# A change to a kernel

A Trainium2 kernel in raw Bass. Each change is traced through the code before it is run; then its result is given, and at the end why.

## The inputs

From the reference program:

~~~python
kernel_name = 'mk_gnn_preln_d4_gnn_r16_d17c29'
~~~

The reference program's inputs, by name, type and shape:

~~~text
x: float32 [6250, 256]
src: int32 [106250]
dst: int32 [106250]
edge_type_8: int32 [106250]
L0_gnn_Wq: float32 [256, 256]
L0_gnn_bq: float32 [256]
L0_gnn_Wk: float32 [256, 256]
L0_gnn_bk: float32 [256]
L0_gnn_Wv: float32 [256, 256]
L0_gnn_bv: float32 [256]
L1_gnn_W_in: float32 [256, 256]
L1_gnn_b_in: float32 [256]
L1_gnn_W_out: float32 [256, 256]
L1_gnn_b_out: float32 [256]
L1_gnn_W_ih: float32 [768, 512]
L1_gnn_b_ih: float32 [768]
L1_gnn_W_hh: float32 [768, 256]
L1_gnn_b_hh: float32 [768]
L2_gnn_weight: float32 [8, 256, 256]
L2_gnn_sl_w: float32 [256, 256]
L2_gnn_sl_b: float32 [256]
L3_gnn_W: float32 [256, 256]
L3_gnn_att_src: float32 [8, 32]
L3_gnn_att_dst: float32 [8, 32]
L3_gnn_bias: float32 [256]
L3_gnn_gamma: float32 [256]
L3_gnn_beta: float32 [256]
~~~

## The kernel

This version passes the check below. Parts that the changes do not touch are left out, as marked.

~~~python
from contextlib import ExitStack
import numpy as np
import concourse.bass as bass
from concourse import mybir
F32, I32, U8, BF16 = mybir.dt.float32, mybir.dt.int32, mybir.dt.uint8, mybir.dt.bfloat16
ALU, ACT, AX = mybir.AluOpType, mybir.ActivationFunctionType, mybir.AxisListType
DVE = mybir.EngineType.DVE
PE = mybir.EngineType.PE
P = 128
N, D, HEADS, DH, RELS, EDGES = 6250, 256, 8, 32, 8, 106250
TILES = 50
NP = TILES * P
COLS = 16 * -(-EDGES // (16 * P))
SLOTS = 880
GROUP = 8
RING = 16
HELD = 3 * GROUP
ITERS = SLOTS // RING
ACCW = D + HEADS
KHW = D + 1
SUMW = ACCW + HEADS
# ... lines 22 to 27 left out
assert P * COLS + (TILES - 1) * (P - 1) < (SLOTS + 1) * P and SLOTS % RING == 0 and 3 * SLOTS % HELD == 0
# ... lines 29 to 45 left out
    def wait(self, n=None):
# ... lines 47 to 53 left out
def build(nc, ctx, a, out):
    def sb(name, shape, dt=F32):
        return ctx.enter_context(nc.sbuf_tensor(name, shape, dt))
    def sem(name):
        return ctx.enter_context(nc.semaphore(name))
    def dram(name, shape, dt=F32):
        return nc.dram_tensor(name, shape, dt).ap()
# ... lines 61 to 66 left out
    def tile_rows(table, t, width=None):
        return table[bass.ds(t * P, P), :] if width is None else table[bass.ds(t * P, P), 0:width]
# ... lines 69 to 79 left out
    rows = sb("rows", [P, RING, ROW])
    oh = sb("oh", [P, 2, GROUP, P])
# ... lines 82 to 106 left out
    psum = ctx.enter_context(nc.psum_tensor("psum", [P, 8, 512], F32))
    stage = sem("stage")
    ring = [sem(f"ring{b}") for b in range(RING)]
# ... lines 110 to 168 left out
    def const_sync(sp):
        for to, name in ((u_dst, "dst"), (u_src, "src"), (u_typ, "typ")):
            sp.dma_start(to, a[name].rearrange("p c -> (p c)").rearrange("(r k) -> r k", k=KEYS)).then_inc(loaded, 16)
# ... lines 172 to 175 left out
    def const_gpsimd(pool):
        g = nc.gpsimd
        for b in range(RING):
            pool.dma_start(oh[:, 0, b, 0:8] if b < GROUP else oh[:, 1, b - GROUP, 0:8],
# ... lines 180 to 191 left out
        for b in range(RING):
# ... lines 193 to 212 left out
    def merge(c, to, of, d, flip=False, hi=None):
        v = nc.vector
        lo, hi = blocks(of, d)[:, :, 0], blocks(of, d)[:, :, 1] if hi is None else hi
        to_lo, to_hi = blocks(to, d)[:, :, 0], blocks(to, d)[:, :, 1]
# ... lines 217 to 339 left out
    def reload_sync(sp):
        sp.wait_ge(flags_set, 1)
        for to, of in ((breaks_on, on16), (breaks_back, back16)):
            sp.dma_start(to.rearrange("(g s) e -> g s e", s=GROUP), of).then_inc(flags_out, 16)
# ... lines 344 to 410 left out
    def carve(*shape, part=P, of=flat):
        size = int(np.prod(shape))
        at = place[0]
        place[0] += 2 * size
        assert place[0] <= of.shape[1]
# ... lines 416 to 429 left out
        def both(i, final=False):
# ... lines 431 to 475 left out
    def project(to, p, w, width, at, size, bias=None):
        for k in range(2):
            mm = nc.tensor.matmul(to, ht[p][:, k * P:(k + 1) * P], w[:, k * width + at:k * width + at + size],
                                  start=k == 0, stop=bias is None and k == 1)
        if bias is not None:
            mm = nc.tensor.matmul(to, ones16, bias, start=False, stop=True)
        return mm
    def load_weights(sp, *pairs):
        for to, of in pairs:
            sp.dma_start(to, of).then_inc(weights_sem, 16)
# ... lines 486 to 490 left out
    def l0_sync(sp):
# ... lines 492 to 495 left out
        def store_hots(first, to):
            for g in range(first, to):
# ... lines 498 to 541 left out
            for g in made[1 if t + 1 < TILES else 0:]:
                hot(g)
            dve.wait_ge(proj_ps, now(t // 2, t % 2))
            nc.vector.tensor_copy(kh3[:, t:t + 1, 0:D].rearrange("p a f -> p (a f)"),
                                  psum[:, 4 + t % 2, 0:D]).then_inc(dve_evac, 1)
    def l0_scalar(act):
        def prepare(i, p):
            root(act, i, p)
            turned_relu(act, i, p)
        def step(i, p, ni, np_):
            if ni is not None:
                prepare(ni, np_)
            act.wait_ge(qv_ps, now(i, p))
            act.wait_ge(out_a[p], 16 * (i + 1))
            nc.scalar.mul(qv[p][:, 0:D], psum[:, 2 + p, 0:D], scale_q)
            nc.scalar.copy(heads_of(qv[p][:, D:]), by_head(psum[:, 2 + p, D:2 * D])).then_inc(a_ready, 1)
        for p in range(2):
            nc.scalar.copy(ends_of(qv[p][:, D:]), ones[:, 0:HEADS])
        prepare(0, 0)
        tile_loop(act, 0, step)
    def l0_tensor(pe):
        def step(i, p, ni, np_):
            pe.wait_ge(ht_ready, now(i, p))
            pe.wait_ge(a_ready, prev(i, p))
            project(psum[:, 2 + p, :], p, wts, W0, 0, 2 * D, brow[:, 0:2 * D]).then_inc(qv_ps, 1)
            if ni is not None:
                turn(pe, ni, np_)
            pe.wait_ge(dve_evac, prev(i, p))
            project(psum[:, 4 + p, 0:D], p, wts, W0, 2 * D, D, brow[:, 2 * D:3 * D]).then_inc(proj_ps, 1)
        pe.wait_ge(weights_sem, 16)
        turn(pe, 0, 0)
        tile_loop(pe, 0, step)
    HOTS = 6
    hot_made, hots_out = sem("hot_made"), [sem(f"hots_out{b}") for b in range(HOTS)]
    oht_flat = oht[:, :, :, :].rearrange("p h g e -> p (h g e)")
    hot_at = [oh[:, b // 2, 4 * (b % 2):4 * (b % 2) + 4].rearrange("p g e -> p (g e)") for b in range(4)]
    hot_buf = [ap.bitcast(BF16) for ap in (*hot_at, oht_flat[:, W0:W0 + 512], oht_flat[:, W0 + 512:W0 + 1024])]
    stage_of(sync=l0_sync, vector=l0_vector, scalar=l0_scalar, tensor=l0_tensor)
    oh_ready, agg_done, acc_done = sem("oh_ready"), sem("agg_done"), sem("acc_done")
    def gather(pool, j, b, table, width, index):
        pool.wait_ge(agg_done, prev(j, b, RING))
        nc.gpsimd.indirect_dma_start(rows[:, b, 0:width], None, table,
                                     bass.IndirectOffsetOnAxis(index, 0)).then_inc(ring[b], 16)
    more_ring = [sem(f"more_ring{b}") for b in range(HELD - RING)]
    AT_ONCE = 4
    def row_landed(m):
        use, b = divmod(m, HELD)
        return (ring[b], landed(ITERS + use)) if b < RING else (more_ring[b - RING], 16 * (use + 1))
    def held_rows(width):
        return flat[:, 0:HELD * width].rearrange("p (r w) -> p r w", w=width)
    def gather_ahead(pool, m, to, table, index):
        if m >= HELD and m % AT_ONCE == 0:
            pool.wait_ge(agg_done, RING + SLOTS + m - HELD + AT_ONCE)
        nc.gpsimd.indirect_dma_start(to, None, table,
                                     bass.IndirectOffsetOnAxis(index, 0)).then_inc(row_landed(m)[0], 16)
    def slot_tiles(engine, s0, count=RING, of=tile_i):
        _, tiles = nc.values_load_multi_w_load_instructions(
            of[0:1, bass.ds(s0, count)], engines=[engine], min_val=0, max_val=TILES - 1,
            skip_runtime_bounds_check_because="a minimum with TILES - 1 made them")
        return tiles
    def slot_places(engine, s0, count, of, start, each):
        _, places = nc.values_load_multi_w_load_instructions(
            of[0:1, bass.ds(s0, count)], engines=[engine], min_val=start, max_val=start + 4 * (TILES - 1) * each,
            skip_runtime_bounds_check_because="a minimum with TILES - 1 made the tiles that they are made of")
        return [p.with_bounds(min_val=start, max_val=start + 4 * (TILES - 1) * each, guaranteed_mod_val=start % 4,
                              out_of_modulus=4) - start for p in places]
    def acc_places(s0, count):
        return slot_places(DVE, s0, count, acc_at_i, ACC_AT, SUMW)
    def at_place(table, place, width):
        return table[:, :].bitcast(U8)[:, bass.ds(place, 4 * width)].bitcast(F32)
    def one_hots(dve, j, s0, h, to=oh, local=dl):
        if to is oh:
            dve.wait_ge(agg_done, prev(j, h * GROUP + GROUP - 1, RING))
        nc.vector.tensor_tensor(
            to[:, h], iota_row[:, :].unsqueeze(1).to_broadcast([P, GROUP, P]),
            local[:, bass.ds(s0 + h * GROUP, GROUP)].unsqueeze(2).to_broadcast([P, GROUP, P]),
# ... lines 618 to 630 stand in the diff
    score_ready, score_ps = sem("score_ready"), sem("score_ps")
    alpha_ready = sem("alpha_ready")
    weight_ready, msg_ready, mark_ready = sem("weight_ready"), sem("msg_ready"), sem("mark_ready")
    row_ps, bound_ps, diff_ps, fall_ps = sem("row_ps"), sem("bound_ps"), sem("diff_ps"), sem("fall_ps")
    within_ready, bound_ready, across_ready = sem("within_ready"), sem("bound_ready"), sem("across_ready")
    begun, group_in = sem("begun"), [sem(f"group_in{h}") for h in range(2)]
    GH = GROUP * HEADS
    def keep_warm(bank, count):
        busy = ident[:, :].bitcast(BF16).unsqueeze(1).to_broadcast([P, 2, 2 * P])
        for _ in range(count):
            nc.tensor.matmul(bank, ones[:, :].bitcast(BF16)[:, 0:P], busy, start=True, stop=True)
    def dot_attention():
        banks = (1, 5, 6, 7)
        groups = [(j, h) for j in range(ITERS) for h in range(2)]
        vat = D
        dot_at = [0]
        def place_of(size, part=P, count=2):
            at = dot_at[0]
            dot_at[0] += count * size
            assert dot_at[0] <= 4000
            return [wts[0:part, at + k * size:at + (k + 1) * size] for k in range(count)]
        LINK = 2 * GROUP
        oh16 = [b.bitcast(BF16).rearrange("p (g e) -> p g e", e=P) for b in place_of(GROUP * P // 2)]
        breaks16 = [b.bitcast(BF16) for b in place_of(P // 2 + 1)]
        padded = place_of(3 * GH)
        score = [b[:, GH:2 * GH] for b in padded]
        within, across = place_of(P), place_of(P)
        running = place_of(P, part=GH)
        link = place_of(HEADS * LINK + 1, part=1)
        onward, bound = place_of(HEADS * LINK, part=1), place_of(HEADS * LINK, part=1)
        first_link = place_of(1, part=1)
        inherited, alpha = place_of(HEADS, part=1), place_of(HEADS)
        ident16 = place_of(P // 2, count=1)[0].bitcast(BF16)
        flipped, paired = place_of(P, count=2)
        negated = place_of(GH, count=1)[0]
        ps_turn = psum[:, 0, :].bitcast(BF16)
        ps_pair = lambda q: psum[:, 2 + q % 2, :]
        ps_score = psum[:, 4, 0:P]
        ps_diff = psum[:, 4, P:P + GH]
        ps_row = psum[0:1, 4, 2 * P:3 * P]
        ps_bound, ps_fall = psum[0:GH, 4, 400:402], psum[:, 0, 0:HEADS]
        def by_link(ap):
            return ap.rearrange("p (h q) -> p h q", q=LINK)
        def at(g):
            return groups[g] if g < len(groups) else None
        def slot(j, h):
            return j * RING + h * GROUP
        def nth(j, h):
            return 2 * j + h + 1
        def group_rows(h):
            return rows[:, h * GROUP:(h + 1) * GROUP, :]
        def value_heads(h):
            return group_rows(h)[:, :, vat:vat + ACCW].rearrange("p s (h d) -> p s h d", d=HW)
        def on_gpsimd(pool):
            for j in range(ITERS):
                for b in range(RING):
                    s = j * RING + b
                    gather(pool, j, b, qv_tab, ROW, src_i[:, s:s + 1])
        def on_sync(sp):
            for j, h in groups:
                g = nth(j, h) - 1
                if j > 0:
                    sp.wait_ge(oht_ps, now(j - 1, h))
                    sp.wait_ge(wide_ready, nth(j - 1, h))
                sp.dma_start(oh16[h].rearrange("p g e -> p (g e)"),
                             hots[g * P:(g + 1) * P, :]).then_inc(group_in[h], 16)
                if j > 0:
                    sp.wait_ge(across_ready, nth(j - 1, h))
                for k, of in enumerate((breaks_on, breaks_back)):
                    sp.dma_start(breaks16[h][k * GH:(k + 1) * GH, 0:P], of[g * GROUP:(g + 1) * GROUP, :].unsqueeze(0)
                                 .to_broadcast([HEADS, GROUP, P])).then_inc(group_in[h], 16)
        def turn_hot(pe, j, h):
            pe.wait_ge(group_in[h], 48 * (j + 1))
            pe.wait_ge(oht_sb, now(j, h - 1))
            for b in range(GROUP):
# ... lines 706 to 721 left out
        def keep_busy(pe, j, h, q, count):
            pe.wait_ge(pair_used, now(j, 4 * h + q, 8))
            keep_warm(ps_pair(q), count)
# ... lines 725 to 736 left out
        def fall_of_node(pe, j, h):
            pe.wait_ge(wide_ready, nth(j, h))
            pe.wait_ge(oht_sb, min(now(j, h + 1), now(ITERS - 1, 1)))
            node = oh[0:1, h, 0]
            nc.tensor.matmul(ps_fall, node, by_link(bound[h])[:, :, 0], start=True, stop=False)
            nc.tensor.matmul(ps_fall, node, inherited[h], start=False, stop=True).then_inc(fall_ps, 1)
        def sums_of(pe, j, h, slots):
            pe.wait_ge(wide_ready, nth(j, h))
            for s in slots:
                if s % 2 == 0:
                    pe.wait_ge(msg_ready, now(j, 4 * h + s // 2, 8))
                aggregate(pe, j, h * GROUP + s, rows[:, h * GROUP + s, vat:vat + ACCW], banks)
# ... lines 749 to 794 left out
        def widen(act, j, h):
            act.wait_ge(group_in[h], 48 * (j + 1))
            act.wait_ge(agg_done, prev(j, h * GROUP + GROUP - 1, RING))
            nc.scalar.copy(oh[:, h].rearrange("p g e -> p (g e)"),
# ... lines 799 to 873 left out
        def lower_sums(dve, c, j, h, place):
            dve.wait_ge(alpha_ready, now(j, h))
            dve.wait_ge(acc_done, now(j, h * GROUP - 1, RING))
# ... lines 877 to 885 left out
        def add(dve, j, h, s, places):
            accumulate(dve, j, h * GROUP + s, places[s], ACCW, banks)
# ... lines 888 to 902 left out
        def on_vector(dve):
# ... lines 904 to 946 left out
            dve.wait_ge(acc_done, now(ITERS - 1, RING - 1, RING))
        stage_of(sync=on_sync, gpsimd=on_gpsimd, tensor=on_tensor, scalar=on_scalar, vector=on_vector)
    edge_ps, top_ps = sem("edge_ps"), sem("top_ps")
    def edge_attention():
        THIRDS = HELD // GROUP
        groups = range(SLOTS // GROUP)
        banks = (1, 3, 5, 6, 7)
        before, slots_before = len(groups), 4 * SLOTS
        edge_at = [0]
        def place_of(size, part=P, count=2):
            at = edge_at[0]
            edge_at[0] += count * size
            assert edge_at[0] <= wts.shape[1]
# ... lines 960 to 988 left out
        def summed(n):
            return RING + slots_before + n + 1
# ... lines 991 to 1055 left out
        def fall_of_node(pe, g):
            pe.wait_ge(wide_ready, nth(g))
            pe.wait_ge(oht_sb, done(min(g + 1, groups[-1])))
            node = oh[0:1, g % 2, 0]
# ... lines 1060 to 1068 left out
        def sums_of(pe, g, slots):
            pe.wait_ge(wide_ready, nth(g))
            for s in slots:
# ... lines 1072 to 1074 left out
                pe.wait_ge(acc_done, summed(n - len(banks)))
                nc.tensor.matmul(psum[:, banks[n % len(banks)], 0:SUMW], oh[:, g % 2, s], held(n),
                                 start=True, stop=True).then_inc(agg_done, 1)
        def keep_busy(count):
            keep_warm(psum[:, 2, :], count)
# ... lines 1080 to 1123 left out
        def widen(act, g):
# ... lines 1125 to 1127 left out
            nc.scalar.copy(oh[:, g % 2].rearrange("p g e -> p (g e)"),
# ... lines 1129 to 1201 left out
        def lower_sums(dve, c, g, place):
            dve.wait_ge(alpha_ready, done(g))
            dve.wait_ge(acc_done, summed(g * GROUP - 1))
# ... lines 1205 to 1214 left out
        def add(dve, g, s, places):
            n = g * GROUP + s
            dve.wait_ge(agg_done, summed(n))
            dve.wait_ge(acc_done, summed(n - 1))
            to = at_place(acc, places[s], SUMW)
            nc.vector.tensor_tensor(to, to, psum[:, banks[n % len(banks)], 0:SUMW], ALU.add).then_inc(acc_done, 1)
# ... lines 1221 to 1235 left out
        def on_vector(dve):
# ... lines 1237 to 1243 left out
            for g in groups:
                more = g + 1 in groups
                if g % 2 == 0:
                    places = acc_places(g * GROUP, RING)
# ... lines 1248 to 1271 left out
            dve.wait_ge(acc_done, summed(SLOTS - 1))
# ... lines 1273 to 1275 left out
    x1b = [row for _ in range(2) for row in carve(D)]
    x1_out = hots_out[0:4]
    def uses_of(k, before, buffers=4):
# ... lines 1279 to 1531 left out
            yield "turn", (2 * m + 1, at)
            for _ in range(3):
                yield None
            dve.wait_ge(upper_kept, n + 2)
            merge(c, keys[1 - at], ps_cols(1), KEYS // 2, hi=upper(1, KEYS // 2))
            at = 1 - at
            for d in (1 << b for b in reversed(range(FIRST_K - 1))):
                yield None
                merge(c, keys[1 - at], keys[at], d)
                at = 1 - at
        assert at == SORTED
        dve.sem_inc(cols_ready, 1)
        yield "slots", 0
        for _ in range(3):
            yield None
        dve.wait_ge(slots_turned, 2)
        c.then(v.tensor_copy(slot_f.rearrange("p (g s) -> p g s", s=GROUP), by_slot(0)))
        yield None
        c.step(v.tensor_scalar(out_src_i, slot_i, (1 << NODE_BIT) - 1, None, ALU.bitwise_and))
        c.step(v.tensor_scalar(tile1_s, slot_i, TILE_BIT, None, ALU.logical_shift_right))
        yield None
        c.then(v.tensor_scalar(local_i, slot_i, NODE_BIT, 255, ALU.logical_shift_right, ALU.bitwise_and))
        c.step(v.tensor_copy(out_dl, local_i))
        c.then(v.tensor_scalar(out_at_i, tile1_s[64:65, :], -1.0, float(TILES - 1), ALU.add, ALU.min))
        c.then(v.tensor_scalar(out_at_i, out_at_i, 4.0 * KHW, float(KH_AT), ALU.mult, ALU.add))
        yield None
        for k in range(5):
            c.step(v.memset(kh3[:, 10 * k:10 * (k + 1), :], 0.0))
            yield None
        c.wait()
        dve.sem_inc(by_source, 1)
    part_tab = dram("part_tab", [NP, 4 * D])
    l1_rows = held_rows(KHW + 3)
    spare = flat[:, HELD * (KHW + 3):HELD * (KHW + 3) + 8 * D].rearrange("p (c f) -> p c f", f=D)
    g_h = wts[:, 0:D]
    g_turned = [spare[:, 2 * p:2 * p + 2] for p in range(2)]
    g_part = [spare[:, 4:8], parts[:, :].rearrange("p (c f) -> p c f", f=D)]
    marks6 = small[:, 28:40].rearrange("p (q c) -> p q c", q=2)
    g_max = small[:, 40:42]
    marks_row = [wts[0:6, 2272 + 64 * p:2272 + 64 * (p + 1)].bitcast(BF16) for p in range(2)]
    h_in, part_out = [sem("h_in0"), sem("h_in1")], [sem("part_out0"), sem("part_out1")]
    half_ready, half_ps, half_sb = sem("half_ready"), sem("half_ps"), sem("half_sb")
    part_ps, part_sb = sem("part_ps"), sem("part_sb")
    EACH = SLOTS // TILES
    W2 = RELS * D + D
    w2_rows, b2_rows = acc[:, 0:2 * W2], acc[:, 2 * W2 + 2 * RELS * D:2 * W2 + 2 * RELS * D + D]
    hwb = [acc[:, 2 * W2 + p * RELS * D:2 * W2 + (p + 1) * RELS * D] for p in range(2)]
    xsb = [acc[:, 2 * W2 + 2 * RELS * D + (1 + p) * D:2 * W2 + 2 * RELS * D + (2 + p) * D] for p in range(2)]
    att_in = sem("att_in")
    def l1_sync(sp):
        for to, name in ((u_src, "src"), (u_dst, "dst")):
            sp.dma_start(to, a[name].rearrange("p c -> (p c)").rearrange("(r k) -> r k", k=KEYS)).then_inc(ends_in, 16)
        sp.wait_ge(pads_ready, 2)
        sp.dma_start(keys_i[0][EROWS:P, :], pads.rearrange("r b j -> r (b j)")).then_inc(pads_in, 16)
        sp.wait_ge(pads_in, 32)
        def load(t):
            if t > 0:
                sp.wait_ge(half_ps, t)
            sp.dma_start(g_h, tile_rows(h1_tab, t)).then_inc(h_in[t % 2], 16)
        sp.wait_ge(by_source, 1)
        load(0)
        for t in range(TILES):
            if t + 1 < TILES:
                load(t + 1)
            sp.wait_ge(part_sb, t + 1)
            sp.dma_start(tile_rows(part_tab, t).rearrange("p (c f) -> p c f", f=D), g_part[t % 2]).then_inc(
                part_out[t % 2], 16)
        load_weights(sp, (w2_rows.rearrange("p (k n) -> p k n", k=2), kmajor(a["w2"], 2)),
                     (b2_rows, a["b2"].to_broadcast([P, D])))
        for p in range(2):
            sp.wait_ge(part_out[p], 16 * TI)
    def l1_gpsimd(pool):
        pool.wait_ge(ones_set, 1)
        for n in range(2 * SLOTS):
            s = n % SLOTS
            if n == SLOTS:
# ... lines 1608 to 1614 stand in the diff
            if t >= TILES:
                return
            p, total = t % 2, acc3[:, t:t + 1, 0:KHW].rearrange("p a f -> p (a f)")
            if phase == 0:
                if t >= 2:
                    dve.wait_ge(half_ps, t - 1)
                c.step(v.tensor_scalar_min(marks6[:, p, 3:6], total[:, D:].to_broadcast([P, 3]), 1.0))
                c.step(v.tensor_scalar_max(g_max[:, p:p + 1], total[:, D:], 1.0))
            if phase == 1:
                c.wait()
                c.step(v.reciprocal(rdeg[:, t:t + 1], g_max[:, p:p + 1]))
            if phase == 2:
                c.wait()
                v.tensor_scalar(total[:, 0:D], total[:, 0:D], rdeg[:, t:t + 1], None, ALU.mult).then_inc(half_ready, 1)
        v.memset(l1_rows[:, :, D:KHW], 1.0).then_inc(ones_set, 1)
        c.step(v.memset(marks6, 1.0))
        one_hots(dve, K1, 0, 0)
        one_hots(dve, K1, 0, 1)
        c.then(v.memset(acc[:, :], 0.0))
        sorting = sort_by_source(dve, c)
        for n in range(2 * SLOTS):
            j, b, s = K1 + n // RING, n % RING, n % SLOTS
            if b == 0:
                places = acc_places(s, RING) if n < SLOTS else slot_places(DVE, s, RING, out_at_i, KH_AT, KHW)
            accumulate(dve, j, b, places[b], KHW, *((IN_BANKS, acc) if n < SLOTS else (OUT_BANKS, kh)))
            after = n + GROUP
            if n % GROUP == 2 and n > GROUP and after < 2 * SLOTS:
                one_hots(dve, K1 + after // RING, after % SLOTS // RING * RING, after % RING // GROUP,
                         local=dl if after < SLOTS else out_dl)
            if n % 3 == 1 and n < SLOTS:
                due[n] = next(sorting, None)
            if n >= SLOTS:
                halve(*divmod(n - SLOTS, EACH))
        assert next(sorting, "end") == "end"
        dve.wait_ge(acc_done, now(K1 + 2 * ITERS - 1, RING - 1, RING))
    def l1_scalar(act):
        for m in range(PHASES):
            for half, d in enumerate((1 << m, KEYS // 2)):
                act.wait_ge(cols_turned, 2 * PHASES + 2 * m + half + 1)
                nc.scalar.copy(upper(half, d), blocks(ps_cols(half), d)[:, :, 1]).then_inc(upper_kept, 1)
        for k in range(TILES):
            p = k % 2
            act.wait_ge(half_ps, k + 1)
            nc.scalar.copy(g_turned[p], psum[:, 0, :].rearrange("p (c f) -> p c f", f=D))
            nc.scalar.copy(marks_row[p], psum[0:6, 1, 0:P]).then_inc(half_sb, 1)
            act.wait_ge(part_ps, k + 1)
            if k >= 2:
                act.wait_ge(part_out[p], 16 * (k // 2))
            nc.scalar.copy(g_part[p][:, 0:2], psum[:, 2, :].rearrange("p (c f) -> p c f", f=D))
            nc.scalar.copy(g_part[p][:, 2:4], psum[:, 3, :].rearrange("p (c f) -> p c f", f=D)).then_inc(part_sb, 1)
    def l1_tensor(pe):
        t = nc.tensor
        def gates_of(k, phase):
            p = k % 2
            turned = [g_turned[p][:, b // 2, b % 2 * P:(b % 2 + 1) * P] for b in range(4)]
            weight = [folded[:, 0], folded[:, 1], w_hh[:, 0], w_hh[:, 1]]
            if phase == 4:
                pe.wait_ge(half_ready, k + 1)
                pe.wait_ge(h_in[p], 16 * (k // 2 + 1))
                pe.wait_ge(half_sb, k)
                for b in range(2):
                    t.transpose(psum[:, 0, b * P:(b + 1) * P], acc3[:, k, b * P:(b + 1) * P], ident[:, :])
            elif phase == 5:
                for b in range(2):
                    t.transpose(psum[:, 0, D + b * P:D + (b + 1) * P], g_h[:, b * P:(b + 1) * P], ident[:, :])
                t.matmul(psum[0:6, 1, 0:P], marks6[:, p], ident[:, :], start=True, stop=True).then_inc(half_ps, 1)
            elif 8 <= phase < 12:
                if phase == 8:
                    pe.wait_ge(half_sb, k + 1)
                    pe.wait_ge(part_sb, k)
                b = phase - 8
                t.matmul(psum[:, 2, :], turned[b], weight[b][:, 0:2 * D], start=b == 0, stop=False)
            elif phase == 12:
                t.matmul(psum[:, 2, :], marks_row[p], gb_in[:, 0:2 * D], start=False, stop=True)
                t.matmul(psum[:, 3, 0:D], turned[0], weight[0][:, 2 * D:], start=True, stop=False)
            elif phase == 13:
                t.matmul(psum[:, 3, 0:D], turned[1], weight[1][:, 2 * D:], start=False, stop=False)
                t.matmul(psum[:, 3, 0:D], marks_row[p], gb_in[:, 2 * D:3 * D], start=False, stop=True)
            elif phase == 14:
                t.matmul(psum[:, 3, D:], turned[2], weight[2][:, 2 * D:], start=True, stop=False)
                t.matmul(psum[:, 3, D:], turned[3], weight[3][:, 2 * D:], start=False, stop=False)
                t.matmul(psum[:, 3, D:], marks_row[p], gb_in[:, 3 * D:], start=False, stop=True).then_inc(part_ps, 1)
            else:
                return False
            return True
        def count(n):
            pe.wait_ge(mask_ready, TILES - 1 + n + 1)
            for b in range(PBLK):
                mm = t.matmul(psum[:, 4, n:n + 1], mask[n % MASKS][:, b * P:(b + 1) * P], one_b[0:EROWS],
                              start=b == 0, stop=b == PBLK - 1)
            mm.then_inc(mask_used, 1)
        def count_pads():
            pe.wait_ge(cnt_ready, 2)
            by_row = tcount.rearrange("p (r b) -> p r b", b=PBLK)
            for b in range(PBLK):
                mm = t.matmul(psum[0:PROWS, 4, 64 + b:64 + b + 1], by_row[:, :, b], ones[:, 0:1], start=True, stop=True)
            mm.then_inc(pads_ps, 1)
        def turn_keys(n, at):
            pe.wait_ge(cols_ready, 2 * PHASES + n + 1)
            for b in range(PBLK):
                mm = t.transpose(ps_cols(n % 2)[:, b * P:(b + 1) * P], keys[at][:, b * P:(b + 1) * P], ident[:, :])
            mm.then_inc(cols_turned, 1)
        def turn_slots():
            pe.wait_ge(cols_ready, 4 * PHASES + 1)
            for s in range(GROUP):
                mm = t.transpose(psum[:, s // 4, (s % 4) * P:(s % 4 + 1) * P], sorted_f[:, s * P:(s + 1) * P], ident[:, :])
            mm.then_inc(slots_turned, 1)
        pe.wait_ge(ones_set, 1)
        for n in range(2 * SLOTS):
            j, b = K1 + n // RING, n % RING
            if n % GROUP == 0:
# ... lines 1726 to 1733 stand in the diff
            if what == "pads":
                count_pads()
            if what == "turn":
                turn_keys(*at)
            if what == "slots":
                turn_slots()
    stage_of(sync=l1_sync, gpsimd=l1_gpsimd, vector=l1_vector, scalar=l1_scalar, tensor=l1_tensor)
    place[0] = common_end
    gx = xb
    gh, gpart, gout, gturned, gpre, gnew, gcand = (carve(n) for n in (D, 4 * D, D, D, 2 * D, D, D))
    cmax, cinv, marks3 = (carve(n) for n in (1, 1, 3))
    marks3_row = [m[0:3] for m in marks_row]
    CHUNKS = [(0, 512), (512, 512), (1024, 512), (1536, 512), (2048, 256)]
    ON_ACT = 3
    g_in, old_in = ([sem(f"{n}{p}") for p in range(2)] for n in ("g_in", "old_in"))
    pre_ready, base_ready, gt_ps, gt_sb, gate_ps = (
        sem(n) for n in ("pre_ready", "base_ready", "gt_ps", "gt_sb", "gate_ps"))
    gate_sum, new_sum, gate_sb, new_ready, cand_ready, step_ready = (
        sem(n) for n in ("gate_sum", "new_sum", "gate_sb", "new_ready", "cand_ready", "step_ready"))
    x2_ready, xs_ready, chunk_ps, chunk_act = (sem(n) for n in ("x2_ready", "xs_ready", "chunk_ps", "chunk_act"))
    ps_out, ps_marks, ps_norm = psum[:, 0, 0:D], psum[0:3, 0, D:D + P], psum[:, 0, 0:D]
    ps_gate, ps_new = psum[:, 1, :], psum[:, 2, 0:D]
    def mix_sync(sp):
        def load(t):
            i, p = at_tile(t)
            if t >= 2:
                sp.wait_ge(step_ready, t - 1)
                sp.wait_ge(base_ready, t - 1)
            sp.dma_start(gpart[p], tile_rows(part_tab, t)).then_inc(g_in[p], 16)
            sp.dma_start(gh[p], tile_rows(h1_tab, t)).then_inc(old_in[p], 16)
            if t >= 2:
                sp.wait_ge(xs_ready, t - 1)
                sp.wait_ge(norm_ready, prev(i, p))
            sp.dma_start(gx[p], tile_rows(x1_tab, t)).then_inc(x_in[p], 16)
        load(0)
        load(1)
        for t in range(TILES):
            i, p = at_tile(t)
            if t + 2 < TILES:
                load(t + 2)
            sp.wait_ge(chunk_act, ON_ACT * (t + 1))
            sp.wait_ge(a_ready, now(i, p))
            sp.dma_start(hw_tab[t * P * RELS:(t + 1) * P * RELS, :].rearrange("(n r) f -> n (r f)", r=RELS),
                         hwb[p]).then_inc(out_a[p], 16)
            sp.wait_ge(b_ready, now(i, p))
            sp.dma_start(tile_rows(xs_tab, t), xsb[p]).then_inc(out_b[p], 16)
        for p in range(2):
            sp.wait_ge(out_a[p], 16 * (2 * TI + 1))
            sp.wait_ge(out_b[p], 16 * (2 * TI + 1))
    def mix_gpsimd(pool):
        g = nc.gpsimd
        def base(t):
            i, p = at_tile(t)
            pool.wait_ge(old_in[p], 16 * (t // 2 + 1))
            pool.wait_ge(x_in[p], 16 * (i + 2))
            g.tensor_tensor(gx[p], gx[p], gh[p], ALU.add).then_inc(base_ready, 1)
        pool.wait_ge(weights_sem, 16 + 32)
        base(0)
        for t in range(TILES):
            i, p = at_tile(t)
            if t + 1 < TILES:
                base(t + 1)
            pool.wait_ge(base_ready, t + 1)
            pool.wait_ge(step_ready, t + 1)
            g.tensor_tensor(gx[p], gx[p], gcand[p], ALU.add).then_inc(x2_ready, 1)
            pool.wait_ge(x2_ready, t + 1)
            pool.wait_ge(out_b[p], 16 * (i - TI + 1))
            g.tensor_tensor(xsb[p], gx[p], b2_rows, ALU.add).then_inc(xs_ready, 1)
    def mix_vector(dve):
        v, c = nc.vector, v_own.bind(dve)
        def prepare(t):
            p, other = t % 2, kh3[:, t:t + 1, :].rearrange("p a f -> p (a f)")
            if t >= 2:
                dve.wait_ge(gt_ps, t - 1)
            c.step(v.tensor_scalar_min(marks3[p], other[:, D:KHW].to_broadcast([P, 3]), 1.0))
            c.then(v.tensor_scalar_max(cmax[p], other[:, D:KHW], 1.0))
# ... lines 1810 to 1876 left out
    def mix_tensor(pe):
# ... lines 1878 to 1889 left out
        def gates(t, to, at, size, freed):
# ... lines 1891 to 1894 left out
            for k in range(2):
                t_.matmul(to, gturned[p][:, k * P:(k + 1) * P], folded[:, 2 + k, at:at + size],
                          start=k == 0, stop=False)
            t_.matmul(to, marks3_row[p], gb_out[:, at:at + size], start=False, stop=True).then_inc(gate_ps, 1)
        def turn_norm(t):
            i, p = at_tile(t)
            pe.wait_ge(norm_ready, now(i, p))
            pe.wait_ge(gt_sb, min(t + 2, TILES))
            for k in range(2):
                mm = t_.transpose(ps_norm[:, k * P:(k + 1) * P], nb[p][:, k * P:(k + 1) * P], ident[:, :])
            mm.then_inc(turn_ps, 1)
        turn_out(0)
        gates(0, ps_gate, 0, 2 * D, gate_sum)
        gates(0, ps_new, 2 * D, D, new_sum)
        turn_out(1)
        pe.wait_ge(weights_sem, 16 + 32)
        for t in range(TILES):
            i, p = at_tile(t)
            if t + 1 < TILES:
                gates(t + 1, ps_gate, 0, 2 * D, gate_sum)
            turn_norm(t)
            if t + 1 < TILES:
                gates(t + 1, ps_new, 2 * D, D, new_sum)
            if t + 2 < TILES:
                turn_out(t + 2)
            pe.wait_ge(ht_ready, now(i - TI, p))
            for k, (at, size) in enumerate(CHUNKS):
                if t >= 1:
                    if k < ON_ACT:
                        pe.wait_ge(chunk_act, ON_ACT * (t - 1) + k + 1)
                    elif k == ON_ACT:
                        pe.wait_ge(a_ready, now(*at_tile(t - 1)))
                    else:
                        pe.wait_ge(b_ready, now(*at_tile(t - 1)))
                project(psum[:, 3 + k, 0:size], p, w2_rows, W2, at, size).then_inc(chunk_ps, 1)
    stage_of(sync=mix_sync, gpsimd=mix_gpsimd, vector=mix_vector, scalar=mix_scalar, tensor=mix_tensor)
    K2 = 3 * ITERS
    l2_rows = held_rows(SUMW)
    W3 = D + 2 * HEADS
    w3_rows = wts[:, 0:2 * W3]
    w3_wide = w3_rows.rearrange("p (k n) -> p k n", k=2)
    att_both = bcast[:, 0:2 * D].rearrange("p (a f) -> p a f", a=2)
    folding = [wts[:, 2 * W3 + k * 2 * D:2 * W3 + (k + 1) * 2 * D].rearrange("p (a f) -> p a f", a=2) for k in range(2)]
    def l2_sync(sp):
        load_weights(sp, (w3_wide[:, :, 0:D], kmajor(a["w3"], 2)))
        sp.dma_start(bcast, a["rows3"].to_broadcast([P, 5 * D])).then_inc(att_in, 16)
    def l2_gpsimd(pool):
        for n in range(SLOTS):
            m = 2 * SLOTS + n
            gather_ahead(pool, m, l2_rows[:, m % HELD, 0:D], hw_tab, rel_i[:, n:n + 1])
    def l2_vector(dve):
        c = v_own.bind(dve)
        one_hots(dve, K2, 0, 0)
        one_hots(dve, K2, 0, 1)
        c.then(nc.vector.memset(acc[:, :], 0.0))
        def fold_scores(k):
            w = w3_wide[:, k, 0:D].unsqueeze(1).to_broadcast([P, 2, D])
            c.then(nc.vector.tensor_tensor(folding[k], w, att_both, ALU.mult))
            c.step(nc.vector.tensor_reduce(w3_wide[:, k, D:].rearrange("p (a h) -> p a h", a=2),
                                           folding[k].rearrange("p a (h d) -> p a h d", d=DH), axis=AX.X, op=ALU.add))
        for n in range(SLOTS):
            j, b = K2 + n // RING, n % RING
            if b == 0:
                places = acc_places(n, RING)
            accumulate(dve, j, b, places[b], D, REL_BANKS)
            if n == 2 * RING + 4:
                dve.wait_ge(att_in, 16)
                dve.wait_ge(weights_sem, 16 + 32 + 16)
                fold_scores(0)
            if n == 2 * RING + 12:
                fold_scores(1)
            after = n + GROUP
            if n % GROUP == 2 and n > GROUP and after < SLOTS:
                one_hots(dve, K2 + after // RING, after // RING * RING, after % RING // GROUP)
        dve.wait_ge(acc_done, now(K2 + ITERS - 1, RING - 1, RING))
    def l2_tensor(pe):
        for n in range(SLOTS):
            j, b = K2 + n // RING, n % RING
            if n % GROUP == 0:
                pe.wait_ge(oh_ready, 2 * (j - K1) + b // GROUP + 1)
# ... lines 1975 to 1981 stand in the diff
    xs_in, x3_out, xh_out = (*x_in, *h_in), (*out_b, *part_out), (*out_a, *hots_out[4:6])
    x_used = sem("x_used")
    def xs_landed(t):
        return 16 * ((3 * TI + 1 if t % 4 < 2 else TI) + t // 4 + 1)
    def x3_stored(t):
        return 16 * ((2 * TI + 1 if t % 4 < 2 else TI) + t // 4 + 1)
    def xh_stored(t):
        return 16 * ((2 * TI + 1 if t % 4 < 2 else uses_of(t % 4 + 2, GROUPS, HOTS)) + t // 4 + 1)
    pairs = kh[:, 3072:3072 + TILES * 2 * HEADS].rearrange("p (t a h) -> p t a h", a=2, h=HEADS)
    def l3_sync(sp):
        def load(t):
            if t >= 4:
                sp.wait_ge(x_used, t - 3)
            sp.dma_start(xs4[t % 4], tile_rows(xs_tab, t)).then_inc(xs_in[t % 4], 16)
        def store_rows(t):
            sp.wait_ge(act_evac, now(t // 2, t % 2))
            sp.dma_start(tile_rows(xh_tab, t), xr[t % 4]).then_inc(xh_out[t % 4], 16)
        for t in range(3):
            load(t)
        for t in range(TILES):
            if t + 3 < TILES:
                load(t + 3)
            sp.wait_ge(a_ready, now(*at_tile(t, 3)))
            sp.dma_start(tile_rows(x3_tab, t), x3b[t % 4]).then_inc(x3_out[t % 4], 16)
            if t >= 1:
                store_rows(t - 1)
        store_rows(TILES - 1)
        for t in range(TILES - 4, TILES):
            sp.wait_ge(x3_out[t % 4], x3_stored(t))
            sp.wait_ge(xh_out[t % 4], xh_stored(t))
    def l3_vector(dve):
        v, c = nc.vector, v_own.bind(dve)
        def sums(t):
            dve.wait_ge(xs_in[t % 4], xs_landed(t))
            if t >= 4:
                dve.wait_ge(x3_out[t % 4], x3_stored(t - 4))
            v.scalar_tensor_tensor(x3b[t % 4], acc3[:, t:t + 1, 0:D].rearrange("p a f -> p (a f)"), rdeg[:, t:t + 1],
                                   xs4[t % 4], ALU.mult, ALU.add).then_inc(x_used, 1)
        spread, gather_stats, variance, inverse, normal = norm_steps(dve, c, x3b, 3)
        def residual(t):
            i, p = at_tile(t, 3)
            dve.wait_ge(norm_ready, now(i, p))
            v.scalar_tensor_tensor(x3b[t % 4], nb[p], 0.0, x3b[t % 4], ALU.max, ALU.add).then_inc(a_ready, 1)
        sums(0)
        dve.wait_ge(x_used, 1)
        variance(0, gather_stats(0, spread(0)))
        for t in range(TILES):
            more = t + 1 < TILES
            if more:
                sums(t + 1)
            n = inverse(t)
            if more:
                dve.wait_ge(x_used, t + 2)
                after_n = spread(t + 1)
            normal(t, n)
            if more:
                after_n = gather_stats(t + 1, after_n)
                variance(t + 1, after_n)
            residual(t)
        dve.wait_ge(act_evac, now(*at_tile(TILES - 1, 0)))
        c.step(v.tensor_scalar(adst_at_i, tile_i, 4.0 * ADSTW, float(ADST_AT), ALU.mult, ALU.add))
        c.step(v.tensor_copy(adst_parts[:, :, 0], pairs[:, :, 1]))
        c.then(v.tensor_tensor(own3, pairs[:, :, 0], pairs[:, :, 1], ALU.add))
        c.step(v.scalar_tensor_tensor(own, own, 0.2, own, ALU.mult, ALU.max))
        for k in range(2):
            c.then(v.tensor_tensor(adst_parts[:, :, k + 1], adst_parts[:, :, k], adst_cut[:, :, k], ALU.subtract))
    def l3_scalar(act):
        def evacuate(t):
            i, p = at_tile(t, 3)
            act.wait_ge(proj_ps, now(i - 2 * TI, p))
            if t >= 4:
                act.wait_ge(xh_out[t % 4], xh_stored(t - 4))
            nc.scalar.copy(heads_of(xr[t % 4]), by_head(psum[:, 2 + p, 0:D]))
            nc.scalar.copy(ends_of(xr[t % 4]), psum[:, 2 + p, D:D + HEADS])
            nc.scalar.copy(pairs[:, t], psum[:, 2 + p, D:D + 2 * HEADS].rearrange(
                "p (a h) -> p a h", h=HEADS)).then_inc(act_evac, 1)
# ... lines 2058 to 2080 left out
    NT, FXH, FX, SQ = FULL + 1, 4, 4, 4
# ... lines 2082 to 2110 left out
    def final_vector(dve):
# ... lines 2112 to 2165 left out
        def scale(t):
            row = fx[t % FX][0:count_of(t)]
            c.step(v.tensor_tensor(total_of(t), total_of(t), by_head(gain_b[0:count_of(t)]), ALU.mult))
            dve.wait_ge(f_in[t % FX], x_landed(t))
            return c.step(v.tensor_tensor(row, row, lift_b[0:count_of(t)], ALU.add))
        n = scale(0)
        for t in range(NT):
# ... lines 2173 to 2176 left out
            row = by_head(fx[t % FX][0:count_of(t)])
            v.tensor_tensor(row, row, total_of(t), ALU.add).then_inc(f_ready, 1)
# ... lines 2179 to 2234 left out
    def start_vector(dve):
        give(dve, 2, var_ready, norm_ready, dve_evac, a_ready, b_ready, score_ready)
        give(dve, 8, pair_used, msg_ready)
        give(dve, RING, acc_done)
# ... lines 2239 to 2241 left out
    def start_tensor(pe):
# ... lines 2243 to 2245 left out
        give(pe, RING, agg_done)
# ... lines 2247 to 2272 left out
def kernel(**inputs):
# ... lines 2274 to 2282 left out
    row = lambda *names: np.concatenate([g[n].reshape(-1) for n in names])[None]
    arrays = {
        "x": x, "src": edges("src", N), "dst": edges("dst", N), "typ": edges("edge_type_8", 0),
        "w0": np.concatenate([g["L0_gnn_Wq"], g["L0_gnn_Wv"], g["L0_gnn_Wk"]], 1),
        "b0": row("L0_gnn_bq", "L0_gnn_bv", "L0_gnn_bk"),
        "w_in": g["L1_gnn_W_in"].T, "w_out": g["L1_gnn_W_out"].T,
        "w_ih": g["L1_gnn_W_ih"].T, "w_hh": g["L1_gnn_W_hh"].T,
        "b1": row("L1_gnn_b_in", "L1_gnn_b_out", "L1_gnn_b_ih", "L1_gnn_b_hh"),
        "w2": np.concatenate([*g["L2_gnn_weight"], g["L2_gnn_sl_w"].T], 1), "b2": row("L2_gnn_sl_b"),
        "w3": g["L3_gnn_W"],
        "rows3": row("L3_gnn_att_src", "L3_gnn_att_dst", "L3_gnn_bias", "L3_gnn_gamma", "L3_gnn_beta"),
# ... lines 2294 to 2296 left out
    args = {k[3:]: nc.dram_tensor(k, v.shape, mybir.dt.from_np(v.dtype), kind="ExternalInput").ap()
# ... lines 2298 to 2302 left out
~~~

## The check

Each version is built for the chip and then run in the instruction-level simulator with its race detector on. The run must end, and the outputs must be finite and agree with the reference within bounds. A version can fail by a data race, a semaphore race, a deadlock, NaN or inf, wrong values, a read of memory that it has not written, or a refusal by the build. The simulator fills memory that was never written with NaN and refuses most reads of bytes that still belong to an earlier tile.

## Change 1, to the kernel above

~~~diff
--- before.py
+++ after.py
@@ -618,13 +618,13 @@
             ALU.is_equal).then_inc(oh_ready, 1)
     def aggregate(pe, j, b, row, banks=(6, 7)):
         pe.wait_ge(acc_done, now(j, b - len(banks), RING))
-        nc.tensor.matmul(psum[:, banks[b % len(banks)], 0:row.shape[1]], oh[:, b // GROUP, b % GROUP], row,
+        nc.tensor.matmul(psum[:, banks[(j * RING + b) % len(banks)], 0:row.shape[1]], oh[:, b // GROUP, b % GROUP], row,
                          start=True, stop=True).then_inc(agg_done, 1)
     def accumulate(dve, j, b, place, width, banks=(6, 7), sums=acc):
         dve.wait_ge(agg_done, now(j, b, RING))
         dve.wait_ge(acc_done, now(j, b - 1, RING))
         to = at_place(sums, place, width)
-        nc.vector.tensor_tensor(to, to, psum[:, banks[b % len(banks)], 0:width], ALU.add).then_inc(acc_done, 1)
+        nc.vector.tensor_tensor(to, to, psum[:, banks[(j * RING + b) % len(banks)], 0:width], ALU.add).then_inc(acc_done, 1)
     oht_ps, oht_sb, wide_ready = sem("oht_ps"), sem("oht_sb"), sem("wide_ready")
     inherit_ready = sem("inherit_ready")
     key_ps, pair_used = sem("key_ps"), sem("pair_used")
@@ -1608,7 +1608,7 @@
                 pool.wait_ge(by_source, 1)
             index = src_i if n < SLOTS else out_src_i
             gather_ahead(pool, n, l1_rows[:, n % HELD, 0:D], h1_tab, index[:, s:s + 1])
-    IN_BANKS, OUT_BANKS, REL_BANKS = (6, 7), (6, 7), (4, 5, 6, 7)
+    IN_BANKS, OUT_BANKS, REL_BANKS = (5, 6, 7), (5, 6, 7), (4, 5, 6, 7)
     def l1_vector(dve):
         v, c = nc.vector, v_own.bind(dve)
         def halve(t, phase):
@@ -1726,8 +1726,8 @@
                 pe.wait_ge(oh_ready, 2 * (j - K1) + b // GROUP + 1)
             pe.wait_ge(*row_landed(n))
             aggregate(pe, j, b, l1_rows[:, n % HELD, 0:KHW], IN_BANKS if n < SLOTS else OUT_BANKS)
-            if n < SLOTS or (n - SLOTS) // EACH >= TILES or not gates_of(*divmod(n - SLOTS, EACH)):
-                keep_warm(psum[:, 5, :], 3)
+            if n >= SLOTS and (n - SLOTS) // EACH < TILES:
+                gates_of(*divmod(n - SLOTS, EACH))
             what, at = due.get(n - 1) or (None, None)
             if what == "count":
                 count(at)
@@ -1975,7 +1975,6 @@
             m = 2 * SLOTS + n
             pe.wait_ge(*row_landed(m))
             aggregate(pe, j, b, l2_rows[:, m % HELD, 0:D], REL_BANKS)
-            keep_warm(psum[:, 0, :], 3)
     stage_of(sync=l2_sync, gpsimd=l2_gpsimd, vector=l2_vector, tensor=l2_tensor)
     place[0] = common_end
     xs4, x3b, xr = ([row for _ in range(2) for row in carve(n)] for n in (D, D, ACCW))
~~~

### Trace

**Step 1. Hunks in order.**
- `aggregate` and `accumulate`: bank index goes from `b % len(banks)` to `(j * RING + b) % len(banks)`. Touches PSUM banks, `agg_done`, `acc_done`. Callers: dot attention, l1, l2.
- `IN_BANKS`, `OUT_BANKS`: (6, 7) becomes (5, 6, 7). `REL_BANKS` unchanged.
- l1 tensor: `keep_warm(psum[:, 5, :], 3)` removed; `gates_of` called when `n >= SLOTS` and tile < TILES.
- l2 tensor: `keep_warm(psum[:, 0, :], 3)` removed.

**Step 2. Semaphore scale.** The body of `now` is left out. `summed(n)` is `RING + slots_before + n + 1`, `give(pe, RING, agg_done)` adds RING, and `gather_ahead` waits on `RING + SLOTS + ...`. These fit now(j, b, RING) = 16 + 16j + b + 1, linear also for negative b. K1 is not printed; `K2 = 3 * ITERS` and `RING + SLOTS` fit K1 = 55.

**Step 3. Four-bank callers.** In dot attention, (16j + b) % 4 = b % 4, since 16 is a multiple of 4. In l2, j starts at 165; 16·165 = 2640, also 0 mod 4. Both keep their old banks on both engines.

**Step 4. Three banks, by hand.** Global slot G = 16j + b.
- n=0: G=880, 880%3=1, bank 6, PE waits acc_done for G=877.
- n=1: bank 7. n=2: G=882, bank 5, wait for 879, the previous user's last count.
- n=3: G=883, bank 6, waits `now(j, 0, RING)`, exactly the reader of n=0.
- Ring edge n=15: G=895, bank 6. n=16: G=896, bank 7, b−3=−13 gives G=893, 893%3=2, bank 7. The old b-based index would have broken here; the new one does not.
- n=880: G=1760, 1760%3=2, bank 7, waits for 1757, %3=2. Same tuple on both sides of the IN/OUT switch.
- n=1759: G=2639, %3=2, waits for 2636, %3=2.
DVE reads with the same formula after `agg_done` reaches G. PE therefore writes a bank only after its last reader has completed, and any DVE read in flight is of another bank.

**Step 5. Does bank 5 hold anything else in l1?** Printed uses: `gates_of` banks 0 to 3; `count` and `count_pads` bank 4; `turn_slots` banks 0 and 1. `ps_cols` is defined in left-out lines. For n < SLOTS, however, the old PE overwrote all of bank 5 after every slot with no wait, so no live sort data could be there. For n ≥ SLOTS the sort is over: `assert next(sorting, "end") == "end"`, and halving touches only SBUF. Bank 5 is free.

**Step 6. Stage edges.** Mix writes chunk k=2 into bank 5 with no wait at t=0. l1's DVE ends on `acc_done` for the last slot, and mix's PE first waits `ht_ready`, which follows later work. Bank 5 stands there exactly as banks 6 and 7 do. `stage_of` is left out. An earlier user of bank 5, dot attention, ends with its own wait for the last `acc_done`.

**Step 7. Gates condition.** EACH = 880//50 = 17, so tiles end at n−SLOTS = 849. Old code short-circuited for n < SLOTS and for quotient ≥ 50 and called `gates_of` otherwise; the new guard selects the same n. At 850 neither calls. The return value is only dropped.

**Step 8. Can PE's extra lead deadlock or overrun?** PE may lead by three slots. At n=10 DVE makes hots for slots 16–23 into half 0, waiting for agg of slot 7, already needed by accumulate 10. PE waits `oh_ready` before slot 16. Row reuse waits on `agg_done`, which follows the matmul itself. Phase 4 of tile k waits `half_ready`, made by DVE after accumulating phase 2, whose aggregate was issued earlier. `turn_keys` waits `cols_ready`, and DVE's resume comes after later aggregates which PE issues once it has acc_done of older slots. No cycle.

**Step 9. Did the removed matmuls order anything?** `keep_warm` carries no wait and no increment. Each aggregate and count group starts with `start=True`, which per the Trainium skill's PSUM page clears the bank's bits first. With one group per bank at a time, nothing accumulated is lost. Bank 5 outputs are KHW = 257 fp32, 1028 bytes, under 2 KiB. Removing l2's bank 0 writes leaves no reader there without a writer, since l2 reads only REL_BANKS.

**Step 10. Weighing.** No fault found. The riskiest new access is PE's write to bank 5 in l1; it is closed by `pe.wait_ge(acc_done, now(j, b - len(banks), RING))` with the global index, and by the former unguarded writes there. Left to doubt are the unprinted `ps_cols`, `now` and stage joins. The forecast is a pass.

Verdict before the run: it passes the check (chance of passing: 91 in 100).

### Result

The version passed the check. It also gave the right result on a Trainium2 chip.

## Why change 1 passed

A near version failed with a data race:

~~~text
PsumBankConflict: PSUM bank conflict (core 0): DVE READ(psum) and the earlier PE WRITE(psum) both use PSUM bank 5, partitions 0-31, and nothing orders them: the earlier instruction is PE instruction #5717 and engine DVE is only synchronized with PE instructions through #5716.
Prior Instruction I-74321 :  PE Matmult wait:S[acc_done]>=910 out=[dt.float32@psum_set+2560:[[4096, 128], [1, 257]]] in=[dt.float32@rows_set+4160:[[8320, 128], [1, 257]], dt.float32@oh_set:[[2048, 128], [1, 128]]] start_tensor_calc=True stop_tensor_calc=True tile_size=(128, 128) tile_position=(0, 0)  update:S[agg_done]++1
[cut]
~~~

From that version to this one:

~~~diff
--- before.py
+++ after.py
@@ -619,5 +619,5 @@
     def aggregate(pe, j, b, row, banks=(6, 7)):
         pe.wait_ge(acc_done, now(j, b - len(banks), RING))
-        nc.tensor.matmul(psum[:, banks[b % len(banks)], 0:row.shape[1]], oh[:, b // GROUP, b % GROUP], row,
+        nc.tensor.matmul(psum[:, banks[(j * RING + b) % len(banks)], 0:row.shape[1]], oh[:, b // GROUP, b % GROUP], row,
                          start=True, stop=True).then_inc(agg_done, 1)
     def accumulate(dve, j, b, place, width, banks=(6, 7), sums=acc):
@@ -625,5 +625,5 @@
         dve.wait_ge(acc_done, now(j, b - 1, RING))
         to = at_place(sums, place, width)
-        nc.vector.tensor_tensor(to, to, psum[:, banks[b % len(banks)], 0:width], ALU.add).then_inc(acc_done, 1)
+        nc.vector.tensor_tensor(to, to, psum[:, banks[(j * RING + b) % len(banks)], 0:width], ALU.add).then_inc(acc_done, 1)
     oht_ps, oht_sb, wide_ready = sem("oht_ps"), sem("oht_sb"), sem("wide_ready")
     inherit_ready = sem("inherit_ready")
~~~

The change could most easily have broken at the edge of a 16-slot ring. PE's only protection for a bank is `pe.wait_ge(acc_done, now(j, b - len(banks), RING))`, which covers the slot three earlier. It is enough only if no later slot used the bank.

With `b % len(banks)` and three banks, b=15 and the next b=0 both give index 0, bank 5, because 16 is not a multiple of 3. With `banks[(j * RING + b) % len(banks)]` the slots 893, 895 and 896 use banks 7, 6 and 7, so slot 896 waits for its bank's last reader.

The near version's message fits. `S[acc_done]>=910` is 16 + 893 + 1, the wait of slot 896, and `rows_set+4160` is 16 rows of 260, the l1 row of that slot. It writes `psum_set+2560`, bank 5. The DVE read is likely `accumulate` of slot 895, whose own increment would bring 912. It is synchronized with PE only through #5716, and the write is #5717.

The deciding rule is in the code: the reuse distance must not be shorter than the wait distance. The PSUM page adds that two engines must be kept apart by bank and quadrant. Two and four banks divide 16, which protected the old index.

The trace in hindsight. One figure in step 4 is false: at n=16 the ring index is b=0, so b − 3 is −3, not −13; the slot it gives, G=893, is right, and so is the conclusion. Step 4 decided it: it ran the index over the ring edge and said that the b-based index "would have broken here", which the near version's message shows at that very slot. Its residues and banks recount correctly.

Step 2 inferred `now` and K1 = 55 from other lines; the 910 in the message, with row offset 4160, supports both. Step 5 could not see `ps_cols` and step 6 could not see `stage_of`; the pass shows no conflict from either. The end of step 8, on `turn_keys` and `cols_ready`, is argued loosely without slot numbers; the run ended, so no deadlock arose there.

To carry over. When the number of rotating PSUM banks changes, check across the edge of the index's period that the writer's wait covers the bank's last reader; where that wait goes back as many slots as there are banks, a per-ring index needs a bank count that divides the ring length.
